# A change to a kernel

A Trainium2 kernel in raw Bass for eight cores. Each change is traced through the code before it is run; then its result is given, and at the end why.

## The inputs

The reference program's inputs, by name, type and shape, before any split over the cores:

~~~text
x: float32 [32, 64, 128]
ctx_1024: float32 [32, 1601, 128]
L0_xattn_Wq: float32 [128, 128]
L0_xattn_bq: float32 [128]
L0_xattn_Wk: float32 [128, 128]
L0_xattn_bk: float32 [128]
L0_xattn_Wv: float32 [128, 128]
L0_xattn_bv: float32 [128]
L0_xattn_Wo: float32 [128, 128]
L0_attn_w_qkv: float32 [128, 384]
L0_attn_b_qkv: float32 [384]
L0_attn_a_q: float32 [8, 16]
L0_attn_b_q: float32 [16, 8]
L0_attn_a_v: float32 [8, 16]
L0_attn_b_v: float32 [16, 8]
L0_attn_w_proj: float32 [128, 128]
L0_attn_b_proj: float32 [128]
L0_ffn_gate_w: float32 [8, 128]
L0_ffn_w1: float32 [8, 512, 128]
L0_ffn_w2: float32 [8, 128, 512]
L0_ffn_w3: float32 [8, 512, 128]
~~~

## The kernel

This version passes the check below. Parts that the changes do not touch are left out, as marked.

~~~python
from contextlib import ExitStack
import concourse.bass as bass
from concourse import mybir
import numpy as np
F32 = mybir.dt.float32
BF16 = mybir.dt.bfloat16
U32 = mybir.dt.uint32
I32 = mybir.dt.int32
ALU = mybir.AluOpType
ACT = mybir.ActivationFunctionType
AX = mybir.AxisListType
CORES = 8
B_ALL, N, C = 32, 64, 128
B = B_ALL // CORES
M = 1601
H, D = 16, 8
T = B * N
TILES = T // 128
PAIRS = H // 2
GROUPS = 2
GP = PAIRS // GROUPS
MT = -(-M // 128)
MPAD = MT * 128
LAST_ROWS = M - 128 * (MT - 1)
# ... lines 25 to 31 stand in the diff
UC = GP * NCUT
HALVES = 2
HC = NCUT // HALVES
HALF = [(CUTS[HC * h][0], sum(w for _, w in CUTS[HC * h:HC * h + HC])) for h in range(HALVES)]
# ... lines 36 to 58 stand in the diff
HT = HID // 128
EPS = 1e-5
ROOT_BITS = float(0x5f3759df)
ROOT_STEPS = 3
ROOT_OPS = 2 + 3 * ROOT_STEPS - 1
SCALE = float(D) ** -0.5
LORA = 2.0
R = 16
# ... lines 67 to 72 stand in the diff
STAGE = {name: n for n, name in enumerate(STAGES)}
A_FROM = GROUPS * (B // TILES) + 1
STAGE_AT = {"turn": 10, "q": 12, "k": 13, "v": 16, "s0": 18, "s1": 20, "w0": 24, "w1": 25, "values": 27, "project": 29}
READ_LAG = 1
SHARED = STAGES[:5]
OWN_BANK = {"s1": 2, "w0": 0, "w1": 1, "values": 2, "project": 0, "turn again": 1, "gate": 0}
# ... lines 79 to 81 left out
EARLY_EXPERTS = 8
JOBS = [(e, (0,)) for e in range(EARLY_EXPERTS)] + [(e, (0, 1)) for e in range(EARLY_EXPERTS, EXPERTS)]
# ... lines 84 to 90 stand in the diff
LORAS = [("aqT", C), ("bbq", C), ("avT", C), ("bbv", C)]
def width(pack):
    return sum(w for _, w in pack)
def column(pack, name):
    at = 0
    for n, w in pack:
        if n == name:
# ... lines 98 to 104 stand in the diff
def neighbour(b, g, k):
    return divmod(GROUPS * b + g + k, GROUPS)
def k_at(b, g, m):
    return (K_AT if b else K_AT_FIRST).get((g, m)) if b + 2 < B else None
# ... lines 109 to 127 stand in the diff
        for g in range(GROUPS):
            for s in range(MT):
# ... lines 130 to 138 left out
                    out.append(("l", 0, L_AT[b, g, s]))
                out += [("a", 0, STAGE[n]) for n in SHARED if STAGE_AT[n] == MT * (GROUPS * b + g - A_FROM) + s]
# ... lines 141 to 151 stand in the diff
        return where.enter_context(nc.sbuf_tensor(name, shape, dt))
    def sem(name):
        return ctx.enter_context(nc.semaphore(name))
    def wait(eng, s, v):
        if v > 0:
            eng.wait_ge(s, v)
    def unit(b, g):
        return GROUPS * b + g
# ... lines 160 to 164 left out
        for name, at in STAGE_AT.items():
# ... lines 166 to 172 left out
    def chunk_of(n):
        return n % GP, n // GP
# ... lines 175 to 180 stand in the diff
        W1T = sb("W1T_sb", [128, EXPERTS, HID])
        W3T = sb("W3T_sb", [128, EXPERTS, HID])
        def of_first(n):
            return first[:, column(FIRST, n)]
        def of_cross(n):
            return cross[:, column(CROSS, n)]
        def of_self(n):
# ... lines 188 to 194 stand in the diff
        eps = sb("eps", [128, 1])
        scratch = sb("scratch", [1, 8])
# ... lines 197 to 204 left out
        xnT = sb("xnT", [128, T])
        bo = sb("bo", [128, C])
        mxc = sb("mxc", [128, 2, GP, NCUT])
# ... lines 208 to 211 left out
        On = sb("On", [128, 2, 128])
# ... lines 213 to 231 left out
        ctxT = sb("ctxT_sb", [128, 2, M], where=early)
        ctx_of = [ctxT[:, 0, :], ctxT[:, 1, :], W1T[:].rearrange("p e h -> p (e h)")[:, 0:M], ctxT[:, 0, :]]
# ... lines 234 to 248 stand in the diff
        K2 = sb("K2", [128, HG, 128])
        P2 = sb("P2", [128, 2, 512])
        P2T = sb("P2T", [128, 2, 512])
        O2 = sb("O2", [128, GROUPS, 128])
# ... lines 253 to 272 stand in the diff
        warm_made = sem("warm_made")
        pads = sem("pads")
# ... lines 275 to 278 left out
        ln_ev = sem("ln_ev")
# ... lines 280 to 292 stand in the diff
        krest1_done = sem("krest1_done")
        khi2_done = sem("khi2_done")
        krest2_done = sem("krest2_done")
        kmid2_done = sem("kmid2_done")
        klo_done = sem("klo_done")
        bank_full = sem("bank_full")
        v_done = sem("v_done")
        qst_done = sem("qst_done")
        s1_done = sem("s1_done")
        max_done = sem("max_done")
        nm_chain = sem("nm_chain")
        max_rows = sem("max_rows")
        s2_done = sem("s2_done")
        exp_done = sem("exp_done")
# ... lines 307 to 354 left out
        def inverse_deviations(eng, n):
            k = (n - 1) // 2
            y, x, t = (a[:, k:k + 1] for a in (rstd, var_eps, newton))
            done = ROOT_OPS * (n - 1)
            for step in range(ROOT_STEPS):
# ... lines 360 to 363 left out
                eng.wait_ge(root, done + 3 * step + 4)
                eng.tensor_tensor(y, y, t, ALU.mult).then_inc(root if step < ROOT_STEPS - 1 else ln_stat, 1)
            eng.wait_ge(ln_stat, 4 * n + 3)
        block = ctx.enter_context(nc.Block())
        @block.sync
        def _(sp):
# ... lines 370 to 416 stand in the diff
            sp.wait_ge(qst_done, GROUPS * B)
            sp.dma_start(W2T[:], t["W2T"]).then_inc(ffn_in, 16)
            for k in range(TILES):
                sp.wait_ge(y_done, 1 + max(j for j, (e, tiles) in enumerate(JOBS) if k in tiles))
                sp.dma_start(out[128 * k:128 * k + 128], x_all[:, k, :]).then_inc(o_out, 16)
            sp.wait_ge(o_out, 16 * TILES)
        @block.gpsimd
        def _(pool):
            fills = [(Kst[0:96, n, :, M:MPAD], 0.0) for n in range(2)]
            fills += [(V[:, n, :, :, 16:32], 1.0) for n in range(2)]
            fills += [(lwq[:].rearrange("p a b c -> p (a b c)"), 0.0), (V2[:].rearrange("p a b c -> p (a b c)"), 0.0)]
# ... lines 428 to 448 stand in the diff
                pool.wait_ge(krest2_done, n + 1)
            def divide(b, g):
                u = unit(b, g)
                wait(pool, x1_done, b)
                pool.wait_ge(den_done, 3 * u + 3)
                nc.gpsimd.tensor_tensor(On[:, g, :], O[:, g, :], den[:, g, :], ALU.mult).then_inc(norm_done, 1)
                pool.wait_ge(norm_done, u + 1)
            def query_parts():
                parts = [qparts[:, n, :] for n in range(3)]
# ... lines 458 to 484 stand in the diff
                nc.gpsimd.tensor_tensor(p, p, den2[:, n % 2, :].unsqueeze(2).broadcast_to((128, 8, N)), ALU.mult)\
# ... lines 486 to 507 left out
        def _(pe):
            mm = nc.tensor.matmul
# ... lines 510 to 515 left out
            def bank(kind, b, c):
                before = ORDER.index((kind, b, c)) - 1
                if before < 0:
                    return
                last, bb, cc = ORDER[before]
                if last == "a":
                    pe.wait_ge(*a_read(bb, STAGES[cc]))
                    return
                if last == "l":
                    read, count = ((lora_ev, 1), (wq2_done, 1), (lora_ev, 7), (lora_ev, 8))[cc]
                    pe.wait_ge(read, count)
# ... lines 527 to 551 stand in the diff
                              ctx_of[b][:, 128 * m:128 * m + w], of_cross("WvT"), start=True, stop=True)
                last.then_inc(bank_full, 1)
            def s1(b, g, n):
                u = unit(b, g)
# ... lines 556 to 582 stand in the diff
                last.then_inc(bank_full, 1)
            def s2(b, g, m):
# ... lines 585 to 598 stand in the diff
            def av(b, g, m):
                u = unit(b, g)
# ... lines 601 to 606 stand in the diff
                for j in range(GP):
                    last = mm(psO[32 * j:32 * j + 32, 0:128], V[0:w, b % 2, m, GP * g + j, :],
                              P[0:w, n % P_SLOTS, 128 * j:128 * j + 128], start=(m == 0), stop=(m == MT - 1))
                last.then_inc(av_done, 1)
            def project_out(b):
# ... lines 612 to 618 left out
                last.then_inc(bank_full, 1)
            pe.wait_ge(warm_made, 1)
            for n in range(WARM):
# ... lines 622 to 649 stand in the diff
                    mm(psM[:, 0:128], of_cross("bv"), of_cross("WoT"), start=True, stop=True)
# ... lines 651 to 838 left out
        def _(act):
            act.dma_start(first[:], t["first"]).then_inc(first_in, 16)
            def load_table(function, k):
                nc.scalar.activation(scratch[0:1, k:k + 1], eps[0:1, :], function)
            def deviations():
                act.wait_ge(ln_stat, 2)
                nc.scalar.activation(std[:], mv[:, :, 1], ACT.Sqrt, bias=eps[:, 0:1]).then_inc(ln_std, 1)
            def evacuate(n, bank):
# ... lines 847 to 871 stand in the diff
                act.wait_ge(bank_full, USE["v", b, c] + 1)
                if b >= 2 and c == 0:
                    act.wait_ge(av_done, MT * unit(b - 1, 0))
                nc.scalar.activation(V[0:w, b % 2, VT * c:VT * c + n, :, 0:16],
                                     v_bank(b, c)[0:w, 0:128 * n].rearrange("p (m a k) -> p m a k", a=PAIRS, k=16),
                                     ACT.Copy).then_inc(v_done, 1)
            def exp(b, g, m):
                u = unit(b, g)
# ... lines 880 to 886 stand in the diff
                nc.scalar.activation(Qst[96:99, b, g, :, :], psM[96:99, :].rearrange("p (j q) -> p j q", j=GP),
                                     ACT.Copy).then_inc(max_rows, 1)
            def read_out(b, g):
                u = unit(b, g)
                act.wait_ge(av_done, MT * u + MT)
                wait(act, norm_done, u - 1)
                nc.scalar.activation(O[:, g, :], psO[:, 0:128], ACT.Copy).then_inc(o_read, 1)
# ... lines 894 to 916 stand in the diff
                    last = nc.scalar.activation(K2[:, a, :], a_bank(k, "k")[:, 128 * a:128 * a + 128], ACT.Identity,
                                                bias=of_self("sbk")[:, a:a + 1])
                last.then_inc(k2_done, 1)
            def read(k, name):
                bank = a_bank(k, name)
# ... lines 922 to 931 left out
                elif name in ("w0", "w1") and k:
                    half = int(name == "w1")
# ... lines 934 to 944 left out
            for b in range(B):
                for g in range(GROUPS):
                    for m in range(MT):
                        prev, nxt = neighbour(b, g, -1), neighbour(b, g, 1)
                        if m == AV_LAG and there(*prev):
                            read_out(*prev)
# ... lines 951 to 956 stand in the diff
                            v_in(b + 1, V_AT[m])
                        if L_AT.get((b, g, m)) == 1:
                            act.wait_ge(bank_full, USE["l", 0, 1] + 1)
                            nc.scalar.activation(Wq2[:], psM, ACT.Copy).then_inc(wq2_done, 1)
# ... lines 961 to 999 left out
        @block.vector
# ... lines 1001 to 1008 stand in the diff
                    dve.wait_ge(*((x1_done, 2 * k + 2) if n % 2 else (x2_done, k + 1)))
# ... lines 1010 to 1016 left out
                if n:
                    y, x = rstd[:, k:k + 1], var_eps[:, k:k + 1]
                    done = ROOT_OPS * (n - 1)
# ... lines 1020 to 1034 left out
            norm_rows(0)
            dve.wait_ge(first_in, 16)
# ... lines 1037 to 1056 stand in the diff
                                           Qall[0:ROWS, GP * g:GP * g + GP, b * N:b * N + N],
                                           head_rows[0:ROWS, h:h + 1], None, ALU.mult)
                last.then_inc(qst_done, 1)
            def chunk_max(b, g, n):
# ... lines 1061 to 1067 stand in the diff
                dve.wait_ge(max_done, S1_NUMBER[b, g, UC - 1] + 1)
                v.tensor_reduce(nmf[:, g, :], mxc[:, g, :, :], AX.X, ALU.max, negate=True).then_inc(nm_chain, 1)
# ... lines 1070 to 1072 left out
                v.tensor_tensor(nmf[:, g, :], nmf[:, g, :], nmp[:, g, :, 0], ALU.subtract).then_inc(nm_chain, 1)
# ... lines 1074 to 1085 left out
            def residual(b):
                dve.wait_ge(bank_full, USE["y", b, 0] + 1)
                dve.wait_ge(bo_done, 2)
# ... lines 1089 to 1112 stand in the diff
                    v.tensor_copy(bo[:], psM[:, 0:128]).then_inc(bo_done, 1)
                    v.tensor_tensor(lw[:], psM[:, 128:384].rearrange("p (a c) -> p a c", a=2),
# ... lines 1115 to 1136 left out
            def read(k, name):
                bank = a_bank(k, name)
# ... lines 1139 to 1143 left out
                elif name in ("s0", "s1"):
                    half = int(name == "s1")
# ... lines 1146 to 1153 left out
                elif name in ("w0", "w1") and k == 0:
                    half = int(name == "w1")
# ... lines 1156 to 1219 left out
            def combine(k):
# ... lines 1221 to 1228 left out
                for n, c in enumerate((comb, comb2)):
                    last = v.tensor_tensor(c[:, k, :], of_self("iota"), topf[:, k, n:n + 1].broadcast_to((128, EXPERTS)),
# ... lines 1231 to 1250 left out
            def add_expert(j):
# ... lines 1252 to 1254 left out
                for n, k in enumerate(tiles):
                    last = v.scalar_tensor_tensor(x_all[:, k, :], ps[:, 5 + j % 2, 128 * n:128 * n + 128],
# ... lines 1257 to 1303 left out
def kernel(**inputs):
# ... lines 1305 to 1307 left out
    xa, at, ff = "L0_xattn_", "L0_attn_", "L0_ffn_"
    f = np.float32
    rows = np.arange(128)
    def by_pair(w):
        o = np.zeros((GP, 32, GROUPS, 2, C), f)
        w = w.reshape(GROUPS, GP, 2, D, C)
        for h in range(2):
            o[:, D * h:D * h + D, :, h, :] = w[:, :, h].transpose(1, 2, 0, 3)
        return o.reshape(128, GROUPS * 2 * C)
    def by_pair_both(w):
        o = np.zeros((GP, 32, GROUPS, C), f)
        o[:, 0:2 * D] = w.reshape(GROUPS, GP, 2 * D, C).transpose(1, 2, 0, 3)
        return o.reshape(128, GROUPS * C)
    def padded(w):
# ... lines 1322 to 1335 stand in the diff
        "head_block": (rows[:, None] // D == rows // D).astype(f), "Wp": a[at + "w_proj"],
        "WpP": by_pair_both(a[at + "w_proj"]), "bp": np.tile(a[at + "b_proj"].reshape(1, C), (128, 1)),
        "gateT": a[ff + "gate_w"].T, "iota": np.tile(np.arange(EXPERTS, dtype=f), (128, 1)),
        "aqT": np.tile(a[at + "a_q"].T, (1, H)), "bbq": np.tile(a[at + "b_q"], (1, H)),
# ... lines 1340 to 1346 stand in the diff
    }
    x = a["x"].reshape(CORES, T, C)
    ctxT = a["ctx_1024"].reshape(CORES, B, M, C).transpose(0, 1, 3, 2)
# ... lines 1350 to 1353 left out
    same = {n: np.ascontiguousarray(v) for n, v in same.items()}
# ... lines 1355 to 1360 left out
~~~

## The check

Each version is built for the chip and then run in the instruction-level simulator with its race detector on. The run must end, and the outputs must be finite and agree with the reference within bounds. A version can fail by a data race, a semaphore race, a deadlock, NaN or inf, wrong values, a read of memory that it has not written, or a refusal by the build. The simulator fills memory that was never written with NaN and refuses most reads of bytes that still belong to an earlier tile. The race detector takes semaphore waits and drains, with what follows from them, as order. Queue order serves between TensorE's matmuls and transposes, except in the row-tile case below; on another engine it does not order a compute instruction's write after an earlier compute instruction's read, whatever the distance. It also counts as data races, when nothing orders them, two engines on one PSUM bank and 32-partition quadrant, reads included; two matmuls from different row tiles of one tiling mode into one bank and quadrant; and two Pool instructions in which different Q7 cores both read or both write the same 16 partitions, the cores being counted from each operand's start partition. A wait on an engine's compute instruction covers its earlier compute instructions. Most reads of SBUF or PSUM bytes last written under another tensor's name are refused, padding included.

## Change 1, to the kernel above

~~~diff
--- before.py
+++ after.py
@@ -25,7 +25,6 @@
 K_PART = [0, 1, 2, 0, 1, 0]
 Q_PART = [0, 0, 0, 1, 1, 2]
 SLOTS = len(K_PART)
-SLOT_ROWS = 2 * D
 ROWS = SLOTS * 2 * D
 CUTS = [(0, 402), (402, 400), (802, 400), (1202, 399)]
 NCUT = len(CUTS)
@@ -36,23 +35,24 @@
 S1_AT = [1, 1, 1, 1, 2, 1, 1, 1, 0, 1, 2, 2, 2]
 S1_AHEAD = UC // 2
 S1_AT_LAST = [2, 2, 2, 2, 1, 1, 1, 1, 1, 1, 1, 1, 0]
-FIRST_AHEAD = UC // 4
-S1_AT_FIRST = [2, 2, 1, 2, 1, 2, 1, 2, 1, 2, 1, 2, 1]
+S1_AT_FIRST = [0, 3, 0, 3, 2, 0, 1, 1, 1, 1, 1, 2, 1]
 M_AT = 9
 K_AT = {(0, 0): 0, (0, 4): 1, (0, 8): 2, (1, 0): 3}
 KMID_AT = {(0, 3): 0, (0, 7): 1, (1, 0): 2, (1, 5): 3}
-K_AT_FIRST = {(0, 5): 0, (0, 8): 1, (0, 12): 2, (1, 1): 3}
-KMID_AT_FIRST = {(0, 8): 0, (0, 11): 1, (1, 3): 2, (1, 5): 3}
-S1_BEFORE_K = UC // 2
+K_AT_FIRST = {(0, 5): 0, (0, 8): 1, (0, 11): 2, (1, 1): 3}
+KMID_AT_FIRST = {(0, 8): 0, (0, 11): 1, (1, 1): 2, (1, 4): 3}
+K1_MID_AT = {2: 0, 3: 1, 4: 2, 5: 3}
 V_AT = {2: 0, 4: 1, 6: 2, 8: 3}
 L_AT = {(0, 1, 10): 0, (1, 1, 10): 1, (1, 1, 12): 2, (2, 0, 2): 3}
 SUMS_AT = {6: 0, 8: 1}
-S1_BANKS = 3
+S2_BANKS = 3
 QST_AT = 3
+FIRST_BANKS = [0, 1, 2, 6, 7]
+NEXT_BANKS = [0, 1, 2, 6]
+S1_BANKS = [0, 1, 2]
 AV_LAG = 4
 P_SLOTS = AV_LAG + 2
 Y_AT = 11
-S2_BACK = [[2, 2, 5] + [3] * (MT - 3), [3] * MT]
 VT = 4
 NV = -(-MT // VT)
 EXPERTS, HID = 8, 512
@@ -67,6 +67,7 @@
 BLOCKS = 4
 N_FILLS = 6
 WARM = 40
+ONES_TWICE = 1.0019378662109375
 HG = H // BLOCKS
 SUM_ROWS = [16 + n % 16 for n in range(32)]
 STAGES = ["turn", "q", "k", "v", "s0", "s1", "w0", "w1", "values", "project", "turn again", "gate"]
@@ -84,7 +85,8 @@
 JOBS += [(e, (1,)) for e in range(EARLY_EXPERTS)]
 UNITS = [(j, at) for j, (e, tiles) in enumerate(JOBS) for at in range(0, HT, HT // len(tiles))]
 LAST_UNIT = [max(n for n, (jj, _) in enumerate(UNITS) if jj == j) for j in range(len(JOBS))]
-FIRST = [("WqT", C), ("ident", 128), ("head_rows", 2), ("pair_heads", GP * 2), ("bq", 1), ("bk", 1), ("WkT", C)]
+FIRST = [("ident", 128), ("WqT0", 128), ("WkT0", 128), ("bq0", 1), ("bk0", 1), ("block_heads", 2 * GROUPS)]
+BASE = [("WqT", C), ("WkT", C), ("bq", 1), ("bk", 1), ("head_rows", 2)]
 CROSS = [("WvT", C), ("WoT", C), ("bv", 128), ("WoP", GROUPS * 2 * C)]
 SELF = [("wqT", C), ("wvT", C), ("head_block", 128), ("Wp", C), ("WpP", GROUPS * C), ("sbv", 128),
         ("wk", HG * 128), ("sbk", HG), ("sbq", 2), ("gateT", EXPERTS), ("iota", EXPERTS), ("bp", C)]
@@ -98,7 +100,8 @@
             return slice(at, at + w)
         at += w
 INS = {
-    "x": (T, C), "ctxT": (B, C, M), "first": (128, width(FIRST)), "cross": (128, width(CROSS)),
+    "x": (T, C), "ctxT": (B, C, M), "first": (128, width(FIRST)), "base": (128, width(BASE)),
+    "cross": (128, width(CROSS)),
     "self": (128, width(SELF)), "lora": (R, width(LORAS)),
     "W1T": (C, EXPERTS, HID), "W3T": (C, EXPERTS, HID), "W2T": (128, EXPERTS, HT, C),
 }
@@ -109,19 +112,24 @@
 def k_middle_at(b, g, m):
     return (KMID_AT if b else KMID_AT_FIRST).get((g, m)) if b + 2 < B else None
 def s1_chunks(b, g):
-    first = FIRST_AHEAD if (b, g) == (0, 0) else S1_AHEAD
-    chunks = [(*neighbour(b, g, 1), n) for n in range(first, UC)]
+    chunks = [(*neighbour(b, g, 1), n) for n in range(S1_AHEAD, UC)]
     chunks += [(*neighbour(b, g, 2), n) for n in range(S1_AHEAD)]
     return [(bb, gg, n) if bb < B else None for bb, gg, n in chunks]
 def s1_at(b, g):
     return {(0, 0): S1_AT_FIRST, (B - 1, 0): S1_AT_LAST}.get((b, g), S1_AT)
 def s1_order():
-    order = [(0, 0, n) for n in range(UC)] + [(0, 1, n) for n in range(FIRST_AHEAD)]
+    order = [(0, 0, n) for n in range(UC)] + [(0, 1, n) for n in range(S1_AHEAD)]
     for b in range(B):
         for g in range(GROUPS):
             order += [c for c in s1_chunks(b, g) if c]
     return order
 S1_NUMBER = {c: n for n, c in enumerate(s1_order())}
+def s1_bank(n):
+    banks = FIRST_BANKS if n < UC else NEXT_BANKS if n < UC + S1_AHEAD else S1_BANKS
+    return banks[n % len(banks)]
+def s1_before(n, bank=None):
+    bank = s1_bank(n) if bank is None else bank
+    return max((i + 1 for i in range(n) if s1_bank(i) == bank), default=0)
 def uses():
     out = [("m", 0, 0)]
     for b in range(B):
@@ -141,11 +149,12 @@
     out.append(("y", B - 1, 0))
     return out
 ORDER = uses()
-FIRST_BANK = [3, 4, 5, 6]
-NOT_SHARED = NCUT + NV + NCUT
-USE = {u: NOT_SHARED + n for n, u in enumerate(u for u in ORDER if u[0] != "a")}
-USE |= {("k", b, c): NCUT * b + c for b in range(2) for c in range(NCUT)}
-USE |= {("v", 0, c): 2 * NCUT + c for c in range(NV)}
+IN_FRONT = [("k0", 0, 0), ("k0", 0, 1), ("k", 0, 0), ("k", 0, 1), ("k0", 0, 2), ("k", 0, 2), ("k0", 0, 3), ("k", 0, 3)]
+IN_FRONT += [("k", 1, c) for c in range(NCUT)] + [("v", 0, 0), ("m", 0, 0)] + [("v", 0, c) for c in range(1, NV)]
+IN_RING = [u for u in IN_FRONT if u[0] != "m"]
+USE = {u: n for n, u in enumerate(IN_FRONT + [u for u in ORDER if u[0] != "a" and u not in IN_FRONT])}
+def front_bank(kind, b, c):
+    return 3 + IN_RING.index((kind, b, c)) % 3
 def perceiver(nc, t, out):
     ctx = ExitStack()
     def sb(name, shape, dt=F32, where=ctx):
@@ -175,6 +184,7 @@
     with ctx:
         x_all = sb("x_all", [128, TILES, C])
         first = sb("first_sb", [128, width(FIRST)])
+        base = sb("base_sb", [128, width(BASE)])
         cross = sb("cross_sb", [128, width(CROSS)])
         selfw = sb("self_sb", [128, width(SELF)])
         lora = sb("lora_sb", [R, width(LORAS)])
@@ -188,7 +198,9 @@
             return selfw[:, column(SELF, n)]
         def of_lora(n):
             return lora[:, column(LORAS, n)]
-        ident, head_rows, pair_heads = of_first("ident"), of_first("head_rows"), of_first("pair_heads")
+        def of_base(n):
+            return base[:, column(BASE, n)]
+        ident, head_rows = of_first("ident"), of_base("head_rows")
         WoP = of_cross("WoP").rearrange("p (g h c) -> p g h c", g=GROUPS, h=2)
         WpP = of_self("WpP").rearrange("p (g c) -> p g c", g=GROUPS)
         identb = sb("identb", [128, 128], BF16)
@@ -234,15 +246,17 @@
         qf = sb("qf", [128, T], where=early)
         qparts = sb("qparts", [128, 3, T], BF16, where=early)
         Qall = sb("Qall", [128, PAIRS, T], BF16, where=early)
-        ones = Qall[:].rearrange("p j t -> p (j t)")[:, 0:MPAD]
         Kpart = sb("Kpart", [128, 2, 3, M], BF16, where=early)
         Krest = sb("Krest", [128, NCUT, CUTS[0][1]], where=early)
         Qst = sb("Qst", [128, B, GROUPS, GP, 128], BF16, where=early)
         Kst = sb("Kst", [128, 2, PAIRS, MPAD], BF16, where=early)
         V = sb("V", [128, 2, MT, PAIRS, 32], where=early)
         P = sb("P", [128, P_SLOTS, 512], where=early)
-        K0 = P[:].rearrange("p n q -> p (n q)")[:, 0:M]
-        Q0 = P[:, P_SLOTS - 1, :].rearrange("p (j q) -> p j q", j=GP)
+        front = W3T[:].rearrange("p e h -> p (e h)")
+        K0 = front[:, 0:M]
+        Q0 = front[:, M:M + 256].rearrange("p (g q) -> p g q", g=GROUPS)
+        Krest0 = front[:, M + 256:M + 256 + NCUT * CUTS[0][1]].rearrange("p (c k) -> p c k", c=NCUT)
+        q0f = On[:, 0, 0:N]
         early.close()
         W2T = sb("W2T_sb", [128, EXPERTS, HT, C])
         Q2 = sb("Q2", [128, HG, 128])
@@ -253,20 +267,25 @@
         sil = sb("sil", [128, 2, 512])
         hT = sb("hT", [128, 2, HT * T])
         ps = ctx.enter_context(nc.psum_tensor("ps", [128, 8, 512], F32))
-        psS1 = ps[:, 0:3, :]
         psS2 = ps[:, 3:6, :]
         psO = ps[:, 6, :]
         psM = ps[:, 7, :]
         def k_bank(b, c):
-            return psM if b >= 2 else ps[:, FIRST_BANK[c], :]
+            return psM if b >= 2 else ps[:, front_bank("k", b, c), :]
         def v_bank(b, c):
-            return psM if b else ps[:, FIRST_BANK[c], :]
+            return psM if b else ps[:, front_bank("v", b, c), :]
+        def rest_of(b, c):
+            return (Krest if b else Krest0)[:, c, 0:CUTS[c][1]]
+        def ones_rows(n, g):
+            return Kst[96:99, n, GP * g:GP * g + GP, :].rearrange("p j m -> p (j m)").bitcast(F32)
         x_in = sem("x_in")
         first_in = sem("first_in")
+        base_in = sem("base_in")
         cross_in = sem("cross_in")
         self_in = sem("self_in")
         ffn_in = sem("ffn_in")
-        ones_in = [sem(f"ones_in{n}") for n in range(2)]
+        ones_in = sem("ones_in")
+        ones_made = [sem(f"ones_made{g}") for g in range(GROUPS)]
         ctx0_in = [sem(f"ctx0_in{h}") for h in range(HALVES)]
         ctx_in = [sem(f"ctx_in{n}") for n in range(B)]
         made = sem("made")
@@ -280,13 +299,12 @@
         proj = sem("proj")
         proj_ev = sem("proj_ev")
         split = sem("split")
-        qall_in = [sem(f"qall_in{g}") for g in range(GROUPS)]
-        k0_in = [[sem(f"k0_in{h}{g}") for g in range(GROUPS)] for h in range(HALVES)]
+        qall_in = sem("qall_in")
         kst_in = [[sem(f"kst_in{n}{g}") for g in range(GROUPS)] for n in range(2)]
-        khi_done = sem("khi_done")
         k0_done = sem("k0_done")
         q0_done = sem("q0_done")
-        krest_done = sem("krest_done")
+        q0_proj = sem("q0_proj")
+        q0_ev = sem("q0_ev")
         kmid_done = sem("kmid_done")
         kf_done = sem("kf_done")
         khi1_done = sem("khi1_done")
@@ -370,47 +388,53 @@
             sp.dma_start(x_all[:], t["x"].rearrange("(n p) c -> p n c", p=128)).then_inc(x_in, 16)
             for h, (at, w) in enumerate(HALF):
                 sp.dma_start(ctx_of[0][:, at:at + w], t["ctxT"][0, :, at:at + w]).then_inc(ctx0_in[h], 16)
+                if h == 0:
+                    sp.dma_start(base[:], t["base"]).then_inc(base_in, 16)
             sp.dma_start(ctx_of[1], t["ctxT"][1]).then_inc(ctx_in[1], 16)
             sp.dma_start(cross[:], t["cross"]).then_inc(cross_in, 16)
-            def ones_rows(n):
-                sp.dma_start(Kst[96:99, n, :, :], ones[96:99, :].unsqueeze(1).broadcast_to((3, PAIRS, MPAD)))\
-                  .then_inc(ones_in[n], 16)
-            sp.wait_ge(made, 1)
-            ones_rows(0)
             def group_rows(g):
                 return slice(C // GROUPS * g, C // GROUPS * (g + 1))
-            def q_slots(g):
+            def q_slots():
                 for s in range(SLOTS):
-                    sp.dma_start(Qall[SLOT_ROWS * s:SLOT_ROWS * (s + 1), GP * g:GP * g + GP, :],
-                                 qparts[group_rows(g), Q_PART[s], :]).then_inc(qall_in[g], 16)
-            def k_slots(b, g, at, w, done):
+                    sp.dma_start(Qall[s:ROWS:SLOTS, :, :], qparts[:, Q_PART[s], :]).then_inc(qall_in, 16)
+            def k_slots(b, g, parts=(0, 1, 2)):
                 for s in range(SLOTS):
-                    sp.dma_start(Kst[SLOT_ROWS * s:SLOT_ROWS * (s + 1), b % 2, GP * g:GP * g + GP, at:at + w],
-                                 Kpart[group_rows(g), b % 2, K_PART[s], at:at + w]).then_inc(done, 16)
+                    if K_PART[s] in parts:
+                        sp.dma_start(Kst[s:ROWS:SLOTS, b % 2, GP * g:GP * g + GP, 0:M],
+                                     Kpart[group_rows(g), b % 2, K_PART[s], :]).then_inc(kst_in[b % 2][g], 16)
             def k_stack(b):
                 sp.wait_ge(klo_done, NCUT * (b + 1))
                 for g in range(GROUPS):
-                    if b >= 2:
-                        sp.wait_ge(s2_done, MT * (unit(b - 2, g) + 1))
-                    k_slots(b, g, 0, M, kst_in[b % 2][g])
+                    sp.wait_ge(s2_done, MT * (unit(b - 2, g) + 1))
+                    k_slots(b, g)
             sp.wait_ge(split, 4)
-            q_slots(0)
-            for g in range(GROUPS):
-                for h, (at, w) in enumerate(HALF):
-                    sp.wait_ge(klo_done, HC * h + HC)
-                    k_slots(0, g, at, w, k0_in[h][g])
-                if g == 0:
-                    q_slots(1)
+            q_slots()
+            sp.wait_ge(khi1_done, NCUT)
+            k_slots(0, 0, (0,))
+            sp.wait_ge(kmid_done, NCUT)
+            k_slots(0, 0, (1,))
+            sp.wait_ge(klo_done, NCUT)
+            k_slots(0, 0, (2,))
             sp.dma_start(ctx_of[2], t["ctxT"][2]).then_inc(ctx_in[2], 16)
-            ones_rows(1)
-            k_stack(1)
+            sp.wait_ge(khi1_done, 2 * NCUT)
+            k_slots(1, 0, (0,))
+            k_slots(0, 1)
+            sp.wait_ge(kmid_done, 2 * NCUT)
+            k_slots(1, 0, (1,))
+            sp.wait_ge(klo_done, 2 * NCUT)
+            k_slots(1, 0, (2,))
+            k_slots(1, 1)
+            for done in ones_made:
+                sp.wait_ge(done, 1)
+            sp.dma_start(Kst[96:99, 1, :, :], Kst[96:99, 0, :, :]).then_inc(ones_in, 16)
             sp.dma_start(selfw[:], t["self"]).then_inc(self_in, 16)
             sp.dma_start(lora[:], t["lora"]).then_inc(self_in, 16)
             sp.wait_ge(bank_full, 1 + USE["v", 0, NV - 1])
             sp.dma_start(ctx_of[3], t["ctxT"][3]).then_inc(ctx_in[3], 16)
+            k_stack(2)
+            sp.wait_ge(s2_done, MT + 1)
             sp.dma_start(W3T[:], t["W3T"]).then_inc(ffn_in, 16)
-            for b in range(2, B):
-                k_stack(b)
+            k_stack(3)
             sp.wait_ge(bank_full, 1 + USE["v", 2, NV - 1])
             sp.dma_start(W1T[:], t["W1T"]).then_inc(ffn_in, 16)
             sp.wait_ge(bank_full, 1 + USE["v", B - 1, NV - 1])
@@ -428,21 +452,23 @@
             for n, (rows, value) in enumerate(fills):
                 nc.gpsimd.memset(rows, value).then_inc(pads, 1)
                 pool.wait_ge(pads, n + 1)
+            nc.gpsimd.memset(ones_rows(0, 1), ONES_TWICE).then_inc(ones_made[1], 1)
+            pool.wait_ge(ones_made[1], 1)
             def k_low(b, c):
                 at, w = CUTS[c]
                 n = NCUT * b + c
                 pool.wait_ge(*((kmid_done, n + 1) if b < 2 else (kmid2_done, n + 1 - 2 * NCUT)))
-                nc.gpsimd.tensor_tensor(Kpart[:, b % 2, 2, at:at + w], Krest[:, c, 0:w],
+                nc.gpsimd.tensor_tensor(Kpart[:, b % 2, 2, at:at + w], rest_of(b, c),
                                         Kpart[:, b % 2, 1, at:at + w], ALU.subtract).then_inc(klo_done, 1)
                 pool.wait_ge(klo_done, n + 1)
             def k_high(b, c):
                 at, w = CUTS[c]
                 n = NCUT * (b - 2) + c
                 if c == 0:
-                    for done in [d for half in k0_in for d in half] if b == 2 else kst_in[1]:
+                    for done in kst_in[b % 2]:
                         pool.wait_ge(done, 16 * SLOTS)
-                pool.wait_ge(kf_done, n + 1 + NCUT)
-                high, rest = Kpart[:, b % 2, 0, at:at + w], Krest[:, c, 0:w]
+                pool.wait_ge(kf_done, NCUT * b + c + 1)
+                high, rest = Kpart[:, b % 2, 0, at:at + w], rest_of(b, c)
                 nc.gpsimd.tensor_copy(high, rest).then_inc(khi2_done, 1)
                 pool.wait_ge(khi2_done, n + 1)
                 nc.gpsimd.tensor_tensor(rest, rest, high, ALU.subtract).then_inc(krest2_done, 1)
@@ -458,27 +484,25 @@
                 pool.wait_ge(proj_ev, 1)
                 nc.gpsimd.tensor_copy(parts[0], qf[:]).then_inc(split, 1)
                 pool.wait_ge(split, 1)
-                pool.wait_ge(q0_done, 1)
                 nc.gpsimd.tensor_tensor(qf[:], qf[:], parts[0], ALU.subtract).then_inc(split, 1)
                 pool.wait_ge(split, 2)
                 nc.gpsimd.tensor_copy(parts[1], qf[:]).then_inc(split, 1)
                 pool.wait_ge(split, 3)
                 nc.gpsimd.tensor_tensor(parts[2], qf[:], parts[1], ALU.subtract).then_inc(split, 1)
                 pool.wait_ge(split, 4)
-            def k_rest(c):
+            def k_rest(b, c):
                 at, w = CUTS[c]
-                pool.wait_ge(khi1_done, c + 1)
-                rest = Krest[:, c, 0:w]
-                nc.gpsimd.tensor_tensor(rest, rest, Kpart[:, 1, 0, at:at + w], ALU.subtract).then_inc(krest1_done, 1)
-                pool.wait_ge(krest1_done, c + 1)
+                pool.wait_ge(khi1_done, NCUT * b + c + 1)
+                rest = rest_of(b, c)
+                nc.gpsimd.tensor_tensor(rest, rest, Kpart[:, b, 0, at:at + w], ALU.subtract).then_inc(krest1_done, 1)
+                pool.wait_ge(krest1_done, NCUT * b + c + 1)
             query_parts()
-            for c in range(NCUT):
-                k_low(0, c)
-            for c in range(0, NCUT, 2):
-                k_rest(c)
-                k_rest(c + 1)
-                k_low(1, c)
-                k_low(1, c + 1)
+            for b in range(2):
+                k_rest(b, 0)
+                for c in range(1, NCUT):
+                    k_rest(b, c)
+                    k_low(b, c - 1)
+                k_low(b, NCUT - 1)
             def weights(n):
                 pool.wait_ge(c_sum, 2 * n + 2)
                 p = P2[:, n % 2, :].rearrange("p (a k) -> p a k", k=N)
@@ -527,25 +551,37 @@
                     return
                 read, of_batch = {"k": (kf_done, NCUT), "v": (v_done, NV), "m": (max_rows, GROUPS),
                                   "y": (x1_done, 1)}[last]
-                pe.wait_ge(read, of_batch * (bb - (last == "k")) + cc + 1)
+                pe.wait_ge(read, of_batch * bb + cc + 1)
+            def bank_in_front(kind, b, c):
+                before = IN_RING.index((kind, b, c)) - 3
+                if before >= 0:
+                    last, bb, cc = IN_RING[before]
+                    pe.wait_ge({"k0": k0_done, "k": kf_done, "v": v_done}[last], NCUT * bb + cc + 1)
+            def first_k_chunk(c):
+                at, w = CUTS[c]
+                bank_in_front("k0", 0, c)
+                if c % HC == 0:
+                    pe.wait_ge(ctx0_in[c // HC], 16)
+                mm(ps[:, front_bank("k0", 0, c), 0:w], of_first("WkT0"), ctx_of[0][:, at:at + w],
+                   start=True, stop=True).then_inc(bank_full, 1)
             def k_chunk(b, c):
                 at, w = CUTS[c]
                 if b >= 2:
                     bank("k", b, c)
-                if b == 1:
-                    pe.wait_ge(k0_done, c + 1)
+                else:
+                    bank_in_front("k", b, c)
                 if b and c == 0:
                     pe.wait_ge(ctx_in[b], 16)
-                if b == 0 and c % HC == 0:
-                    pe.wait_ge(ctx0_in[c // HC], 16)
-                mm(k_bank(b, c)[:, 0:w], of_first("WkT"), ctx_of[b][:, at:at + w], start=True, stop=True)\
+                mm(k_bank(b, c)[:, 0:w], of_base("WkT"), ctx_of[b][:, at:at + w], start=True, stop=True)\
                     .then_inc(bank_full, 1)
             def v_chunk(b, c):
                 if b:
                     bank("v", b, c)
                     pe.wait_ge(ctx_in[b], 16)
                 else:
-                    pe.wait_ge(kf_done, c + 1)
+                    bank_in_front("v", 0, c)
+                    if c == 0:
+                        pe.wait_ge(cross_in, 16)
                 for m in range(VT * c, min(VT * c + VT, MT)):
                     w = 128 if m < MT - 1 else LAST_ROWS
                     last = mm(v_bank(b, c)[0:w, 128 * (m - VT * c):128 * (m - VT * c) + 128],
@@ -556,27 +592,27 @@
                 j, c = chunk_of(n)
                 at, w = CUTS[c]
                 number = S1_NUMBER[b, g, n]
-                if u == 0:
+                to = ps[:, s1_bank(number), 0:w]
+                if b == 0:
                     if n == 0:
                         pe.wait_ge(q0_done, 1)
                     if j == 0:
                         pe.wait_ge(k0_done, c + 1)
-                    wait(pe, max_done, number + 1 - S1_BANKS)
-                    mm(psS1[:, number % S1_BANKS, 0:w], Q0[:, j, :], K0[:, at:at + w], start=True, stop=True)\
-                        .then_inc(s1_done, 1)
+                    if number == FIRST_BANKS.index(7):
+                        pe.wait_ge(proj_ev, 1)
+                    wait(pe, max_done, s1_before(number))
+                    block = slice(32 * j, 32 * j + 32)
+                    mm(to, Q0[block, g, :], K0[block, at:at + w], start=True, stop=True).then_inc(s1_done, 1)
                     return
                 if n == 0:
                     pe.wait_ge(qst_done, u + 1)
-                if n % (HC * GP) == 0:
-                    if b:
-                        pe.wait_ge(kst_in[b % 2][g], 16 * SLOTS * ((b + 1) // 2))
-                    else:
-                        pe.wait_ge(k0_in[c // HC][g], 16 * SLOTS)
-                wait(pe, max_done, number + 1 - S1_BANKS)
-                mm(psS1[:, number % S1_BANKS, 0:w], Qst[0:ROWS, b, g, j, :], Kst[0:ROWS, b % 2, GP * g + j, at:at + w],
+                    pe.wait_ge(kst_in[b % 2][g], 16 * SLOTS * (b // 2 + 1))
+                wait(pe, max_done, s1_before(number))
+                mm(to, Qst[0:ROWS, b, g, j, :], Kst[0:ROWS, b % 2, GP * g + j, at:at + w],
                    start=True, stop=True).then_inc(s1_done, 1)
             def max_to_rows(b, g):
-                bank("m", b, g)
+                if b or g:
+                    bank("m", b, g)
                 pe.wait_ge(nm_chain, 5 * unit(b, g) + 5)
                 for j in range(GP):
                     last = mm(psM[96:99, 128 * j:128 * j + 128], nmp[:, g, j, :], identb[:], start=True, stop=True)
@@ -585,14 +621,17 @@
                 u = unit(b, g)
                 if m == 0:
                     pe.wait_ge(max_rows, u + 1)
+                if b == 0 and m == 0:
+                    pe.wait_ge(kst_in[0][g], 16 * SLOTS)
+                    pe.wait_ge(ones_made[g], 1)
                 if u == 0 and m == 0:
-                    for half in k0_in:
-                        pe.wait_ge(half[g], 16 * SLOTS)
+                    pe.wait_ge(v_done, NV)
                 if u == GROUPS and m == 0:
-                    pe.wait_ge(ones_in[1], 16)
-                wait(pe, exp_done, MT * u + m + 1 - S2_BACK[g][m])
+                    pe.wait_ge(ones_in, 16)
+                n = MT * u + m
+                wait(pe, exp_done, n + 1 - S2_BANKS)
                 for j in range(GP):
-                    last = mm(psS2[:, (m + g) % 3, 128 * j:128 * j + 128],
+                    last = mm(psS2[:, n % S2_BANKS, 128 * j:128 * j + 128],
                               Kst[0:ROWS + 3, b % 2, GP * g + j, 128 * m:128 * m + 128],
                               Qst[0:ROWS + 3, b, g, j, :], start=True, stop=True)
                 last.then_inc(s2_done, 1)
@@ -601,6 +640,8 @@
                 if m == 0:
                     pe.wait_ge(v_done, NV * (b + 1))
                     wait(pe, o_read, u)
+                    if u == 0:
+                        pe.wait_ge(max_done, s1_before(len(S1_NUMBER), 6))
                 n = MT * u + m
                 pe.wait_ge(exp_done, n + 1)
                 w = 128 if m < MT - 1 else LAST_ROWS
@@ -622,28 +663,36 @@
                 mm(ps[:, 2, 0:128], warm[:], warm[:], start=True, stop=True)
             pe.wait_ge(first_in, 16)
             turn_tiles(0, ps[:, 0, :])
+            def first_s1(g, c):
+                for n in range(GP * c, GP * c + GP):
+                    s1(0, g, n)
+            first_k_chunk(0)
+            pe.wait_ge(ln_ev, 1)
+            mm(ps[:, 0, T:T + N], of_first("WqT0"), xnT[:, 0:N], start=True, stop=True).then_inc(q0_proj, 1)
+            first_k_chunk(1)
+            pe.wait_ge(base_in, 16)
+            mm(psM[:, 0:T], of_base("WqT"), xnT[:], start=True, stop=True).then_inc(proj, 1)
+            first_s1(0, 0)
             k_chunk(0, 0)
-            pe.wait_ge(ln_ev, 1)
-            mm(ps[:, 0, T:2 * T], of_first("WqT"), xnT[:], start=True, stop=True).then_inc(proj, 1)
-            for c in range(1, NCUT):
-                k_chunk(0, c)
-            pe.wait_ge(proj_ev, 1)
-            for n in range(S1_BEFORE_K):
-                s1(0, 0, n)
+            k_chunk(0, 1)
+            first_s1(0, 1)
+            first_k_chunk(2)
+            k_chunk(0, 2)
+            first_s1(0, 2)
+            first_k_chunk(3)
+            k_chunk(0, 3)
+            first_s1(0, 3)
             for c in range(NCUT):
                 k_chunk(1, c)
-            for n in range(S1_BEFORE_K, UC):
-                s1(0, 0, n)
-            pe.wait_ge(cross_in, 16)
-            for c in range(NV):
-                v_chunk(0, c)
-            pe.wait_ge(pads, N_FILLS)
-            pe.wait_ge(ones_in[0], 16)
+            v_chunk(0, 0)
             pe.wait_ge(made, 2)
             max_to_rows(0, 0)
-            for n in range(FIRST_AHEAD):
-                s1(0, 1, n)
-            pe.wait_ge(v_done, NV)
+            first_s1(1, 0)
+            v_chunk(0, 1)
+            v_chunk(0, 2)
+            first_s1(1, 1)
+            v_chunk(0, 3)
+            pe.wait_ge(pads, N_FILLS)
             def into_projections(part):
                 bank("l", 0, part)
                 if part == 0:
@@ -847,25 +896,26 @@
                 act.wait_ge(ln_tr, n + 1)
                 nc.scalar.activation(xnT[:, norm_columns(n)], bank[:, 0:128 * len(norm_tiles(n))], ACT.Copy)\
                   .then_inc(ln_ev, 1)
+            def first_k_in(c):
+                at, w = CUTS[c]
+                act.wait_ge(bank_full, USE["k0", 0, c] + 1)
+                nc.scalar.activation(K0[:, at:at + w], ps[:, front_bank("k0", 0, c), 0:w], ACT.Identity,
+                                     bias=of_first("bk0")).then_inc(k0_done, 1)
             def k_in(b, c):
                 at, w = CUTS[c]
                 act.wait_ge(bank_full, USE["k", b, c] + 1)
-                if b == 0:
-                    nc.scalar.activation(K0[:, at:at + w], k_bank(0, c)[:, 0:w], ACT.Identity, bias=of_first("bk"))\
-                      .then_inc(k0_done, 1)
-                    act.wait_ge(k0_done, c + 1)
-                    nc.scalar.activation(Kpart[:, 0, 0, at:at + w], K0[:, at:at + w], ACT.Copy).then_inc(khi_done, 1)
-                    return
-                act.wait_ge(klo_done, NCUT * (b - 1) + c + 1)
-                nc.scalar.activation(Krest[:, c, 0:w], k_bank(b, c)[:, 0:w], ACT.Identity, bias=of_first("bk"))\
+                if b > 1:
+                    act.wait_ge(klo_done, NCUT * (b - 1) + c + 1)
+                nc.scalar.activation(rest_of(b, c), k_bank(b, c)[:, 0:w], ACT.Identity, bias=of_base("bk"))\
                   .then_inc(kf_done, 1)
-                if b == 1:
-                    act.wait_ge(kf_done, c + 1)
-                    nc.scalar.activation(Kpart[:, 1, 0, at:at + w], Krest[:, c, 0:w], ACT.Copy).then_inc(khi1_done, 1)
+            def k_high(b, c):
+                at, w = CUTS[c]
+                act.wait_ge(kf_done, NCUT * b + c + 1)
+                nc.scalar.activation(Kpart[:, b, 0, at:at + w], rest_of(b, c), ACT.Copy).then_inc(khi1_done, 1)
             def k_middle(b, c):
                 at, w = CUTS[c]
-                act.wait_ge(krest1_done if b else krest_done, c + 1)
-                nc.scalar.activation(Kpart[:, b, 1, at:at + w], Krest[:, c, 0:w], ACT.Copy).then_inc(kmid_done, 1)
+                act.wait_ge(krest1_done, NCUT * b + c + 1)
+                nc.scalar.activation(Kpart[:, b, 1, at:at + w], rest_of(b, c), ACT.Copy).then_inc(kmid_done, 1)
             def v_in(b, c):
                 n = min(VT, MT - VT * c)
                 w = 128 if c < NV - 1 else LAST_ROWS
@@ -880,7 +930,7 @@
                 act.wait_ge(s2_done, MT * u + m + 1)
                 n = MT * u + m
                 wait(act, av_done, n + 1 - P_SLOTS)
-                nc.scalar.activation(P[:, n % P_SLOTS, :], psS2[:, (m + g) % 3, :], ACT.Exp).then_inc(exp_done, 1)
+                nc.scalar.activation(P[:, n % P_SLOTS, :], psS2[:, n % S2_BANKS, :], ACT.Exp).then_inc(exp_done, 1)
             def rows(b, g):
                 act.wait_ge(bank_full, USE["m", b, g] + 1)
                 act.wait_ge(qst_done, unit(b, g) + 1)
@@ -894,23 +944,32 @@
             act.wait_ge(made, 1)
             load_table(ACT.Sqrt, 0)
             deviations()
+            load_table(ACT.Exp, 1)
             evacuate(0, ps[:, 0, :])
+            act.wait_ge(base_in, 16)
+            first_k_in(0)
+            first_k_in(1)
+            for c in range(HC):
+                k_in(0, c)
+                k_high(0, c)
+            for c in range(HC, NCUT):
+                first_k_in(c)
+                k_in(0, c)
+                k_high(0, c)
+                k_middle(0, c - HC)
+            k_in(1, 0)
+            k_middle(0, 2)
+            k_in(1, 1)
+            k_middle(0, 3)
+            k_in(1, 2)
+            k_in(1, 3)
+            act.wait_ge(pads, N_FILLS)
+            v_in(0, 0)
+            rows(0, 0)
+            for c in range(1, NV):
+                v_in(0, c)
             for c in range(NCUT):
-                k_in(0, c)
-                if c:
-                    k_middle(0, c - 1)
-            k_middle(0, NCUT - 1)
-            load_table(ACT.Exp, 1)
-            for c in range(NCUT):
-                k_in(1, c)
-            k_middle(1, 0)
-            k_middle(1, 1)
-            act.wait_ge(pads, N_FILLS)
-            for c in range(NV):
-                v_in(0, c)
-            rows(0, 0)
-            k_middle(1, 2)
-            k_middle(1, 3)
+                k_high(1, c)
             def keys(k, tiles):
                 act.wait_ge(k2_pe, k + 1)
                 for a in tiles:
@@ -951,6 +1010,8 @@
                         if m == M_AT + 1 and there(*nxt):
                             rows(*nxt)
                         exp(b, g, m)
+                        if (b, g) == (0, 0) and m in K1_MID_AT:
+                            k_middle(1, K1_MID_AT[m])
                         if (c := k_at(b, g, m)) is not None:
                             k_in(b + 2, c)
                         if g == 1 and m in V_AT and b + 1 < B:
@@ -1001,8 +1062,8 @@
         def _(dve):
             v = nc.vector
             v.memset(warm[:], 0.0).then_inc(warm_made, 1)
-            v.memset(eps[:], EPS)
-            v.memset(ones[96:99, :], 1.0).then_inc(made, 1)
+            v.memset(eps[:], EPS).then_inc(made, 1)
+            v.memset(ones_rows(0, 0), ONES_TWICE).then_inc(ones_made[0], 1)
             def statistics(n):
                 if n:
                     k = (n - 1) // 2
@@ -1037,20 +1098,20 @@
             v.tensor_copy(identb[:], ident).then_inc(made, 1)
             def queries():
                 dve.wait_ge(proj, 1)
-                v.tensor_scalar(qf[:], ps[:, 0, T:2 * T], of_first("bq"), SCALE, ALU.add, ALU.mult).then_inc(proj_ev, 1)
-                dve.wait_ge(proj_ev, 1)
-                v.tensor_tensor(Q0.rearrange("p j (h q) -> p (j h) q", h=2),
-                                qf[:, 0:N].unsqueeze(1).broadcast_to((128, GP * 2, N)),
-                                pair_heads.unsqueeze(2).broadcast_to((128, GP * 2, N)), ALU.mult).then_inc(q0_done, 1)
-            def k_rest(c):
-                at, w = CUTS[c]
-                dve.wait_ge(khi_done, c + 1)
-                v.tensor_tensor(Krest[:, c, 0:w], K0[:, at:at + w], Kpart[:, 0, 0, at:at + w], ALU.subtract)\
-                 .then_inc(krest_done, 1)
+                dve.wait_ge(base_in, 16)
+                v.tensor_scalar(qf[:], psM[:, 0:T], of_base("bq"), SCALE, ALU.add, ALU.mult).then_inc(proj_ev, 1)
+            def first_queries():
+                dve.wait_ge(q0_proj, 1)
+                v.tensor_scalar(q0f, ps[:, 0, T:T + N], of_first("bq0"), SCALE, ALU.add, ALU.mult).then_inc(q0_ev, 1)
+                dve.wait_ge(q0_ev, 1)
+                v.tensor_tensor(Q0.rearrange("p g (h q) -> p (g h) q", h=2),
+                                q0f.unsqueeze(1).broadcast_to((128, 2 * GROUPS, N)),
+                                of_first("block_heads").unsqueeze(2).broadcast_to((128, 2 * GROUPS, N)), ALU.mult)\
+                 .then_inc(q0_done, 1)
             def k_middle(b, c):
                 at, w = CUTS[c]
                 dve.wait_ge(krest2_done, NCUT * (b - 2) + c + 1)
-                v.tensor_copy(Kpart[:, b % 2, 1, at:at + w], Krest[:, c, 0:w]).then_inc(kmid2_done, 1)
+                v.tensor_copy(Kpart[:, b % 2, 1, at:at + w], rest_of(b, c)).then_inc(kmid2_done, 1)
             def query_stack(b, g):
                 for h in range(2):
                     last = v.tensor_scalar(Qst[0:ROWS, b, g, :, N * h:N * h + N],
@@ -1061,7 +1122,7 @@
                 j, c = chunk_of(n)
                 number = S1_NUMBER[b, g, n]
                 dve.wait_ge(s1_done, number + 1)
-                v.tensor_reduce(mxc[:, g, j, c:c + 1], psS1[:, number % S1_BANKS, 0:CUTS[c][1]], AX.X, ALU.max)\
+                v.tensor_reduce(mxc[:, g, j, c:c + 1], ps[:, s1_bank(number), 0:CUTS[c][1]], AX.X, ALU.max)\
                  .then_inc(max_done, 1)
             def split_max(b, g):
                 u = unit(b, g)
@@ -1089,24 +1150,16 @@
                 r = N * (b % 2)
                 x = x_all[r:r + N, b // 2, :]
                 v.tensor_tensor(x, psM[r:r + N, 0:C], x, ALU.add).then_inc(x1_done, 1)
+            first_queries()
             queries()
-            k_rest(0)
-            k_rest(1)
-            chunk_max(0, 0, 0)
-            k_rest(2)
-            chunk_max(0, 0, 1)
-            k_rest(3)
-            for n in range(2, UC - GP):
-                chunk_max(0, 0, n)
-            dve.wait_ge(qall_in[0], 16 * SLOTS)
-            query_stack(0, 0)
-            for n in range(UC - GP, UC):
+            for n in range(UC):
                 chunk_max(0, 0, n)
             split_max(0, 0)
-            dve.wait_ge(qall_in[1], 16 * SLOTS)
+            dve.wait_ge(qall_in, 16 * SLOTS)
+            query_stack(0, 0)
+            for n in range(S1_AHEAD):
+                chunk_max(0, 1, n)
             query_stack(0, 1)
-            for n in range(FIRST_AHEAD):
-                chunk_max(0, 1, n)
             def into_projections(part):
                 dve.wait_ge(bank_full, USE["l", 0, part] + 1)
                 if part == 0:
@@ -1322,14 +1375,18 @@
         o = np.zeros((w.shape[0], HG, BLOCKS, 32), f)
         o[..., 0:D] = w.reshape(-1, BLOCKS, HG, D).transpose(0, 2, 1, 3)
         return o.reshape(-1, HG * 128)
-    turn = np.arange(C).reshape(GROUPS, GP, 2 * D).transpose(0, 2, 1).ravel()
+    channels = np.arange(C).reshape(GROUPS, GP, 2 * D)
+    turn, turn_q = channels.transpose(0, 2, 1).ravel(), channels.transpose(2, 0, 1).ravel()
+    blocks = channels.transpose(1, 0, 2).ravel()
     wqkv, bqkv = a[at + "w_qkv"], a[at + "b_qkv"].reshape(3, C, 1)
     parts = {
-        "WqT": a[xa + "Wq"].T[:, turn], "WkT": a[xa + "Wk"].T[:, turn], "WvT": a[xa + "Wv"].T, "WoT": a[xa + "Wo"].T,
-        "WoP": by_pair(a[xa + "Wo"].T), "bq": a[xa + "bq"][turn].reshape(C, 1), "bk": a[xa + "bk"][turn].reshape(C, 1),
+        "WqT": a[xa + "Wq"].T[:, turn_q], "WkT": a[xa + "Wk"].T[:, turn], "WvT": a[xa + "Wv"].T, "WoT": a[xa + "Wo"].T,
+        "WoP": by_pair(a[xa + "Wo"].T), "bq": a[xa + "bq"][turn_q].reshape(C, 1), "bk": a[xa + "bk"][turn].reshape(C, 1),
+        "WqT0": a[xa + "Wq"].T[:, blocks], "WkT0": a[xa + "Wk"].T[:, blocks], "bq0": a[xa + "bq"][blocks].reshape(C, 1),
+        "bk0": a[xa + "bk"][blocks].reshape(C, 1),
+        "block_heads": (rows[:, None] % 32 // D == np.arange(2 * GROUPS)).astype(f),
         "bv": np.tile(a[xa + "bv"].reshape(C, 1), (1, 128)),
-        "ident": np.eye(128, dtype=f), "head_rows": (rows[:, None] // D % 2 == np.arange(2)).astype(f),
-        "pair_heads": (turn[:, None] // D == np.arange(GP * 2)).astype(f),
+        "ident": np.eye(128, dtype=f), "head_rows": (rows[:, None] // (D * SLOTS) == np.arange(2)).astype(f),
         "wqT": wqkv[:, 0:C].T, "wvT": wqkv[:, 2 * C:].T, "wk": padded(wqkv[:, C:2 * C]),
         "sbq": np.tile(bqkv[0], (1, 2)), "sbv": np.tile(bqkv[2], (1, 128)),
         "sbk": padded(bqkv[1].reshape(1, C)).reshape(HG, 128).T,
@@ -1340,7 +1397,7 @@
         "avT": np.tile(a[at + "a_v"].T, (1, H)), "bbv": np.tile(a[at + "b_v"], (1, H)),
     }
     same = {name: np.concatenate([parts[n] for n, _ in pack], 1)
-            for name, pack in (("first", FIRST), ("cross", CROSS), ("self", SELF), ("lora", LORAS))}
+            for name, pack in (("first", FIRST), ("base", BASE), ("cross", CROSS), ("self", SELF), ("lora", LORAS))}
     same |= {
         "W1T": a[ff + "w1"].transpose(2, 0, 1), "W3T": a[ff + "w3"].transpose(2, 0, 1),
         "W2T": a[ff + "w2"].transpose(2, 0, 1).reshape(HT, 128, EXPERTS, C).transpose(1, 2, 0, 3),
~~~

### Trace

1. Hunks, in order.
- Constants: SLOT_ROWS, FIRST_AHEAD, S1_BEFORE_K and S2_BACK go. S1_AT_FIRST, K_AT_FIRST and KMID_AT_FIRST change. K1_MID_AT and the bank lists arrive.
- Packs: `first` carries block-ordered weights; `base` is new, with `base_in`.
- S1 numbering, `s1_bank`, `s1_before`; IN_FRONT and IN_RING give USE and banks 3 to 5.
- K0, Q0 and Krest0 move into W3T; q0f into On. Ones rows become memsets.
- SP: strided slot DMAs, `kst_in` also for batch 0, W3T load later.
- Pool: one ones memset, `k_rest(b, c)`.
- PE: 32-row s1 for batch 0, new prologue. ACT and DVE prologues follow it.
- Host: `turn_q`, `blocks`, `head_rows`, `block_heads`.

2. Constants. UC = 16, S1_AHEAD = 8. S1_AT_FIRST sums to 0+3+0+3+2+0+1+1+1+1+1+2+1 = 16, equal to 8 chunks of (0,1) plus 8 of (1,0). The first 8 are gone by m = 4, before M_AT = 9.

3. Layout. With `turn`, source row g·64 + i·4 + j holds row i of pair (g,j). `Kst[s:ROWS:SLOTS, ...]` takes rows s+6i for i = 0..15, over 4 pairs: same traversal. `turn_q` gives i·8 + g·4 + j, matching `Qall[s:ROWS:SLOTS, :, :]` over 8 pairs. Head is i//8 = row//48, as `head_rows` now says. The partition step of 6 is in dim 0 of a DMA, which is where the Trainium skill's DMA page says the partition comes from. Matmul operands in Kst and Qst still use 0:96, or 0:99 in s2.

4. Block layout. `blocks` puts pair (g,j) row i at 32j + 16g + i. `rows % 32 // D` equals 2g + h. Q0[block j, g, (h q)] therefore keeps one head and zeros the other group, so a K=32 product is the pair's score. bq0 and bk0 use the same order.

5. Views in W3T: 1601 + 256 + 4·402 = 3465 ≤ 4096 columns. Who overwrites them? `sp.dma_start(W3T[:]...)` follows klo_done 4, kmid_done 4 and `s2_done` ≥ 14, even 26 through k_stack(2). PE issued s1(0,1,15) by m = 4 of (0,0), before s2(0,1,0), so the last K0 and Q0 reads are covered. `rest_of` uses Krest for b ≥ 1. q0f is last read by the DVE before any den_done, which `divide` awaits.

6. Space: base adds 260 columns = 1040 bytes, first loses 24, so growth is 1016 bytes. The printed tensors that coexist with the early ones come to roughly 194 KB against about 208 KiB. The small tensors in omitted lines prevent a full total.

7. Ones. 1.0019378662109375 is 1 + 16256/2^23, the word 0x3F803F80: two bf16 ones. 4·1664 bf16 make 3328 words, aligned. DVE writes g = 0, Pool g = 1 behind its last fill's wait and followed by its own. PE waits `ones_made[g]`; the copy to slot 1 waits both, and s2(1,0,0) waits `ones_in`. `made` reaches 1 at eps and 2 at identb, so the old counts still fit.

8. bank_full order. PE issues k0·0, k0·1, k(0,0), k(0,1), k0·2, k(0,2), k0·3, k(0,3), k(1,0..3), v0, m, v1, v2, v3. IN_FRONT lists exactly this. Ring indices 0..15 map to banks 3,4,5 in turn. Index 3 waits k0_done 1; 4 k0_done 2; 5 kf_done 1; 6 kf_done 2; 7 k0_done 3; 8 kf_done 3; 9 k0_done 4; 11 kf_done 5; 14 kf_done 8; 15 v_done 1. All name the previous reader. s2(0,0,0) takes bank 3 after v_done 4, and then n waits exp_done n-2.

9. S1 banks. Numbers 0..15 use 0,1,2,6,7; 16..23 use 0,1,2,6; later 0,1,2. Number 5 waits max_done 1, 15 waits 11, 16 waits 16, 17 waits 12, 24 waits 21, 27 waits 25. Do different row tiles share a bank unsynchronised? The PSUM page warns of two row tiles in one bank × quadrant; every reuse here passes a DVE maximum of the earlier matmul. Number 2 follows the warm-up in bank 2: number 0 waited q0_done, which follows q0_proj and thus the warm-up.

10. Banks shared with others. Bank 0: the q0 projection waits ln_ev, and s1 waits q0_done after the DVE read. Bank 7: number 4 waits proj_ev; `max_to_rows(0, 0)` has no bank wait, but nm_chain 5 follows all 16 maxima, 14 included. Bank 6: av at u = 0 waits `s1_before(len(S1_NUMBER), 6)` = 24, after number 23. The maximum for 23 is in the DVE prologue, so that wait ends.

11. Prologue cycle hunt. DVE: first_queries, queries, 16 maxima, split_max, qall_in. Pool's query_parts needs only proj_ev among the new waits. ACT: k_middle(0,0) needs k_rest(0,0), which needs khi1_done 1, given earlier. Pool k_low(0,0) needs kmid_done 1, given after khi1_done 3. ACT's v_in(0,0), then rows(0,0), need v0, m and qst_done 1; PE's v3 needs v_done 1. None needs a later item.

12. Could s1(1,0,0) at m = 6 hang? It needs kst_in[1][0] at 96, hence klo_done 8, hence k_middle(1,3), after exp(0,0,5). Pool: k_low(1,0) needs m = 2, k_rest(1,2), k_low(1,1) m = 3, k_rest(1,3), k_low(1,2) m = 4. exp 5 needs s2(0,0,5), in a step before 6 unless omitted loop lines order it otherwise. SP's k_slots(0,1) needs khi1_done 8, in ACT's prologue. This closes.

13. Slot counts. Parts give 3+2+1 = 6 DMAs, 96 per batch and group. Batch 0 waits 96, batch 2 192; batch 1 96, batch 3 192. Can batch-2 increments meet a wait for 96? k_stack(2) waits s2_done 13 then 26, after PE's waits; Pool's wait precedes klo_done 9. No intermediate count is waited on.

14. Batch 2. k_in(2,c) at steps 5, 8, 11 and 14 (unit (0,1), m = 1) waits klo_done 5+c, so Krest is free. k_high waits both kst_in[0], then kf_done 9+c. DVE k_middle at 8, 11, 14, 17 comes after each. `bank` uses NCUT·bb + cc + 1, which matches the longer kf_done.

15. New operands' sources: bk0 in `first` reaches ACT through bank_full, since PE waited first_in. `base` is awaited by PE, DVE and ACT before use. Cross waits before v0; pads before s2. Pool's dropped q0_done wait guarded qf, which Q0 no longer reads.

16. No printed line yields a fault. The riskiest access is the first av into bank 6, closed by the max_done 24 wait; next is W3T's overwrite, closed by s2_done. Remaining doubt lies in omitted loop order and total space. Forecast: it should pass.

Verdict before the run: it passes the check (chance of passing: 85 in 100).

### Result

The version passed the check. It also gave the right result on a Trainium2 chip.

## Why change 1 passed

A near version failed with a data race:

~~~text
RaceCondition: Serialization hazard (Pool instruction with Q7 core 0 writing SBUF partitions 96-111 then Pool instruction with Q7 core 6 writing SBUF partitions 96-111): the earlier instruction is Pool instruction #11 and engine Pool is only synchronized with Pool instructions through #10 when the current instruction issues; two Q7 cores both reading, or both writing, the same 16 SBUF partitions at the same time can corrupt data and hang the Pool engine (seen on trn2 hardware). Make the Pool engine wait for the earlier instruction's completion before it issues the current one.
Earlier instruction:
[cut]
~~~

From that version to this one:

~~~diff
--- before.py
+++ after.py
@@ -454,4 +454,5 @@
                 pool.wait_ge(pads, n + 1)
             nc.gpsimd.memset(ones_rows(0, 1), ONES_TWICE).then_inc(ones_made[1], 1)
+            pool.wait_ge(ones_made[1], 1)
             def k_low(b, c):
                 at, w = CUTS[c]
~~~

The most fragile place is the new Pool fill `nc.gpsimd.memset(ones_rows(0, 1), ONES_TWICE)`. `ones_rows` starts at partition 96 and Q7 cores are counted from the operand's start, so core 0 writes the block 96-111. Later full-height Pool instructions start at partition 0, and there core 6 writes that block.

The rule comes from the message: two Q7 cores both writing the same 16 partitions need a completion wait between the instructions. The Trainium skill's GPSIMD page agrees that consecutive Pool instructions are no barrier between cores.

The near version differs only by `pool.wait_ge(ones_made[1], 1)`. Its message has core 0 and then core 6 writing 96-111, with Pool synchronized only through #10 when #11 is the earlier instruction. #11 is this memset: it is the only printed Pool write that starts at partition 96, and the one added line waits for it. The later one is likely `nc.gpsimd.tensor_copy(parts[0], qf[:])`, the next Pool compute instruction in the printed order; the listing is cut. The wait between them, `pool.wait_ge(proj_ev, 1)`, covers DVE work that does not depend on the memset. The added wait orders the pair. Each earlier fill has its own `pool.wait_ge(pads, n + 1)`.

Before the change the ones were a DVE memset, so no Pool operand of this kind stood there. This version also gave the right result on the chip; the near version on a chip is not run.

The trace in hindsight. The forecast was right. Step 7 mentions the deciding wait ("followed by its own") but gives only the use of `ones_made` by PE and SP. It never counts Q7 cores from partition 96, so the real hazard was not tested, and step 16 ranks bank 6 and W3T as riskiest instead. Recounted: 3465 columns in W3T, 3328 words of ones, 24 for bank 6, 192 for batch 2. Step 6's roughly 194 KB was an estimate, and step 12 leaned on left-out loop order. The pass settles both doubts: the build found space and the loop ended.

To carry over. When a change adds a Pool compute instruction whose operand starts above partition 0, count its Q7 cores from that start. Check for a wait on its completion or an explicit drain before the next Pool instruction in which another core reads the 16 partitions that it reads, or writes the 16 that it writes.
